# A change to a kernel

A Trainium2 kernel in raw Bass. Each change is traced through the code before it is run; then its result is given, and at the end why.

## The inputs

From the reference program:

~~~python
kernel_name = 'mk_seq_preln_d1_jaxref_r8_c625b3'
~~~

The reference program's inputs, by name, type and shape:

~~~text
L0_attn_x: float32 [4, 1024, 256]
L0_attn_Wqa: float32 [256, 64]
L0_attn_Wqb: float32 [64, 3072]
L0_attn_Wkva: float32 [256, 128]
L0_attn_Wkvb: float32 [64, 4096]
L0_attn_Wout: float32 [2048, 256]
L0_ffn_gate_w: float32 [64, 256]
L0_ffn_mask_up_w: float32 [8, 256, 8]
L0_ffn_gate_proj_w: float32 [8, 176, 256]
L0_ffn_up_proj_w: float32 [8, 176, 256]
L0_ffn_down_proj_w: float32 [8, 256, 176]
L0_ffn_inv_map: int32 [8, 8]
~~~

## The kernel

This version passes the check below. Parts that the changes do not touch are left out, as marked.

~~~python
import numpy as np
import concourse.bass as bass
from concourse import mybir
from contextlib import ExitStack
F32 = mybir.dt.float32
F32R = mybir.dt.float32r
BF16 = mybir.dt.bfloat16
I32 = mybir.dt.int32
ALU = mybir.AluOpType
ACT = mybir.ActivationFunctionType
AX = mybir.AxisListType
B, N, D = 4, 1024, 256
H, NOPE, VD, ROPE = 16, 128, 128, 64
QH = NOPE + ROPE
RANK = 64
P = 128
KC = D // P
NT = N // P
PAIRS = H // 2
# ... lines 20 to 22 left out
G, GS, I, E, TOPK = 8, 8, 176, 64, 8
GI = G * I
MC = GI // P
GU = 2 * I
QC = 512
NC2 = N // QC
PW = [[(4 * c + j + 1) * P for j in range(4)] for c in range(NC2)]
# ... lines 30 to 33 left out
WQ = 2 * P
def mm(nc, out, lhsT, rhs, start, stop):
    return nc.tensor.matmul(out, lhsT, rhs, start=start, stop=stop, skip_group_check=True)
# ... lines 37 to 45 left out
def attention_prepare(nc, t, ins):
    with ExitStack() as ctx:
        def sb(name, shape, dt=F32):
            return ctx.enter_context(nc.sbuf_tensor(name, shape, dt))
        def sem(name):
            return ctx.enter_context(nc.semaphore(name))
# ... lines 52 to 58 left out
        stats, aggr = sb("stats", [P, B, NT, 6]), sb("aggr", [P, 2, NT, 2])
        vareps, rstd = sb("vareps", [P, 2, NT]), sb("rstd", [P, 2, NT])
# ... lines 61 to 122 left out
        TENSOR = [TX(2, 1, 0), TX(2, 0, 0), TX(2, 0, 1), TX(2, 1, 1), PJ(2, 0, "q"), PJ(2, 0, "k"),
# ... lines 124 to 155 left out
        def before(b, n=1):
# ... lines 157 to 160 left out
        def bank(x):
# ... lines 162 to 232 left out
        def _(pe):
# ... lines 234 to 266 left out
            job = {"xT_ps": transpose_x, "proj_ps": project, "values_ps": transpose_values, "prod_ps": products}
# ... lines 268 to 273 left out
        def _(act):
# ... lines 275 to 322 left out
            job = {"in_high": in_high, "x_normal": normalize, "xT_high": input_high, "xq_high": query_input,
# ... lines 324 to 328 left out
        def _(dve):
# ... lines 330 to 341 left out
            def input_low(x):
                _, b, k, g = x
                to = (slice(None), turn(b) % 2, k, slice(g * QC, (g + 1) * QC))
# ... lines 345 to 386 left out
            job = {"in_low": in_low, "stats_done": statistics, "xT_low": input_low, "xq_low": query_low,
# ... lines 388 to 392 left out
        def _(pool):
# ... lines 394 to 408 left out
            def key_low(x):
# ... lines 410 to 412 left out
                return nc.gpsimd.tensor_tensor(t.kTl[:, b % 2, cols], rot1[:, c, :], t.kTh[:, b % 2, cols].bitcast(F32),
                                               ALU.subtract)
            job = {"scale_ready": scale, "k_added": key_sum, "k_low": key_low}
            nc.gpsimd.memset(minus_half[:], -0.5)
            for x in POOL:
# ... lines 418 to 423 stand in the diff
    t.hl_sign, t.eid = sb("hl_sign", [P, 2]), sb("eid", [P, 2])
    t.inv_raw = sb("inv_raw", [P, t.words * E], I32)
    t.inv_f, t.inv_n, t.onehot = sb("inv_f", [P, E]), sb("inv_n", [P, E]), sb("onehot", [P, 2, E])
    t.x2 = [sb("x2_0", [P, HT, D])]
    t.stats, t.aggr, t.rstd = sb("f_stats", [P, HT, 6]), sb("f_aggr", [P, HT, 2]), sb("f_rstd", [P, HT])
# ... lines 429 to 431 left out
    t.mass = sb("mass", [P, 2, HT, G])
    t.spot_v = Spots(sb("f_spot_v", [1, 64]))
    t.lg, t.sc, t.rest, t.wsel = (t.mask[:, k * HT * E:(k + 1) * HT * E].rearrange("p (t e) -> p t e", e=E)
                                  for k in range(4))
# ... lines 436 to 443 stand in the diff
    t.gw_h, t.gw_l = sem("gate_w_high"), sem("gate_w_low")
    t.st1, t.st2, t.ve, t.rs = sem("f_stats_done"), sem("f_aggr_done"), sem("f_vareps_done"), sem("f_rstd_done")
    t.xn_ready, t.xT_ps, t.xT_h, t.xT_l = sem("f_xn_ready"), sem("f_xT_ps"), sem("f_xT_h"), sem("f_xT_l")
    t.lg_ps, t.lg_sub, t.lg_exp, t.w_sel = sem("logits_ps"), sem("logits_shifted"), sem("logits_exp"), sem("w_selected")
# ... lines 448 to 458 stand in the diff
    nc.sync.dma_start(t.gw_raw[:], ins["gate_w"]).then_inc(t.r_loaded, 16)
    nc.sync.dma_start(t.hl_sign[:], ins["hl_sign"]).then_inc(t.r_loaded, 16)
    nc.sync.dma_start(t.eid[:], ins["eid"]).then_inc(t.r_loaded, 16)
    nc.sync.dma_start(t.inv_raw[:], ins["inv_map"].partition_broadcast(P)).then_inc(t.r_loaded, 16)
def router_weights_high(nc, t):
    nc.scalar.wait_ge(t.r_loaded, 16 * 4)
    nc.scalar.copy(t.gw[:, :, 0, :], t.gw_raw[:]).then_inc(t.gw_h, 1)
def router_weights_low(nc, t):
    nc.vector.wait_ge(t.gw_h, 1)
    nc.vector.tensor_tensor(t.gw[:, :, 1, :], t.gw_raw[:], t.gw[:, :, 0, :].bitcast(F32), ALU.subtract).then_inc(t.gw_l, 1)
def router_tensor(nc, t, H, part, bank):
    pe = nc.tensor
    if part in (0, 1):
# ... lines 472 to 515 left out
    if part in (0, 1):
# ... lines 517 to 530 left out
def router_vector(nc, t, H, part, bank):
# ... lines 532 to 549 left out
    elif part in (1, 2):
# ... lines 551 to 569 left out
    elif part == 5:
# ... lines 571 to 574 left out
        dve.tensor_tensor(t.wsel, t.sc, t.rest, ALU.subtract).then_inc(t.w_sel, 1)
    elif part == 6:
# ... lines 577 to 579 left out
        dve.tensor_reduce(out=t.mass[:, H % 2].rearrange("p t g -> p (t g)"), in_=fl, axis=AX.X, op=ALU.add)
        step(dve.tensor_scalar(lgf, fl, 0.0, -1.0e9, ALU.is_equal, ALU.mult))
        step(dve.tensor_tensor(lgf, fl, lgf, ALU.add))
        step(dve.tensor_reduce(out=t.r8[:], in_=lgf, axis=AX.X, op=ALU.max))
        dve.tensor_tensor(lgf, lgf, t.r8[:].unsqueeze(2).to_broadcast([P, HT * G, GS]), ALU.subtract)\
            .then_inc(t.fl_sub, 1)
    else:
        scf = t.sc.rearrange("p t (g s) -> p (t g) s", s=GS)
        dve.wait_ge(t.fl_exp, H + 1)
        step(dve.tensor_reduce(out=t.r8[:], in_=scf, axis=AX.X, op=ALU.add))
        step(dve.reciprocal(t.r8[:], t.r8[:]))
        step(dve.tensor_tensor(scf, scf, t.r8[:].unsqueeze(2).to_broadcast([P, HT * G, GS]), ALU.mult))
        dve.tensor_copy(t.soft_h[:], scf).then_inc(t.soft_rdy, 1)
        dve.wait_ge(t.soft_rdy, 4 * H + 1)
        dve.tensor_copy(t.sst.rearrange("p m (r h s) -> p m r h s", r=2, h=2)[:, :, :, 0, :],
                        t.soft_h[:].bitcast(F32).unsqueeze(2).to_broadcast([P, HT * G, 2, GS])).then_inc(t.soft_rdy, 1)
        for r in range(2):
            dve.tensor_tensor(t.sst[:, :, (2 * r + 1) * GS:(2 * r + 2) * GS], scf, t.soft_h[:].bitcast(F32),
                              ALU.subtract).then_inc(t.soft_rdy, 1)
# ... lines 599 to 610 left out
def router_root(nc, t, H):
    pool = nc.gpsimd
    pool.wait_ge(t.st2, HT * (H + 1))
# ... lines 614 to 622 stand in the diff
        def sb(name, shape, dt=F32):
            return ctx.enter_context(nc.sbuf_tensor(name, shape, dt))
# ... lines 625 to 635 stand in the diff
        linv_b = sb("linv_b", [P, 2, QC])
        banks = ctx.enter_context(nc.psum_tensor("aps", [P, 8, 512], F32))
        sps = banks[:, 0:4, :].rearrange("p b n -> p (b n)")
        tps = banks[:, 4:7, :]
        ops = banks[:, 7, :]
        wq_loaded = [sem("wq_even_loaded"), sem("wq_odd_loaded")]
# ... lines 642 to 648 stand in the diff
        l_inv, l_rep, l_ps, l_sb = (sem("rowsums_inverted"), sem("inverses_repeated"), sem("inverses_ps"),
                                    sem("inverses_sb"))
        t_ready, pv_done = sem("pT_ready"), sem("pv_done")
# ... lines 652 to 656 left out
        x2_v = t.x2_dram.rearrange("b (t p) d -> b p t d", p=P)
        def Q(c, a):
            return ("q", c, a)
# ... lines 660 to 663 left out
        def T(c, kb, a):
            return ("t", c, kb, a)
        def PV(c, first, count):
            return ("p", c, first, count)
        def Y(c, i):
            return ("y", c, i)
# ... lines 670 to 673 left out
        def OUT(c, kb, a):
            return ("out", c, kb, a)
# ... lines 676 to 683 left out
        def INV(c):
            return ("inv", c)
        def REP(c):
            return ("rep", c)
        def LOUT(c):
            return ("lout", c)
        def O(c):
            return ("o", c)
        def OHIGH(c):
            return ("ohigh", c)
        def OLOW(c):
            return ("olow", c)
        def ACC(c, i):
            return ("acc", c, i)
        TENSOR = [T(1, 1, 0), T(1, 3, 1), S(0, 1, 0), S(0, 0, 0), S(0, 1, 2), T(1, 0, 1), S(0, 0, 2), Q(1, 1),
# ... lines 699 to 718 left out
        BANK = {S(0, 1, 0): 1, S(0, 0, 0): 2, S(0, 1, 2): 3, S(0, 0, 2): 0, Q(1, 1): 1, L(1): 2, Y(0, 0): 3,
                S(0, 0, 1): 0, S(0, 1, 1): 1, S(0, 1, 3): 2, S(0, 0, 3): 3, Q(1, 0): 0, Q(0, 1): 1,
                S(1, 1, 2): 2, Q(0, 0): 0, L(0): 1, S(1, 0, 3): 2, S(1, 0, 0): 0, S(1, 1, 0): 2, S(1, 0, 2): 0,
                S(1, 0, 1): 2, Y(0, 1): 0, Y(1, 0): 1, S(1, 1, 1): 2, S(1, 1, 3): 0, Y(1, 1): 2}
# ... lines 723 to 736 stand in the diff
        def age(x):
            if x[0] in ("q", "rot", "add", "high", "low"):
# ... lines 739 to 749 left out
        TS = [x for x in TENSOR if x[0] == "t"]
# ... lines 751 to 767 left out
        def count(x, r):
            return COUNT[KIND[x[0]], x, r]
# ... lines 770 to 797 left out
        def _(sp):
            def load_wq(pair):
                sp.dma_start(t.wqs[:, pair % 2].bitcast(F32), t.wq_dram[pair % PAIRS]).then_inc(wq_loaded[pair % 2], 16)
            def half(v, c):
                return v[:, 4 * c:4 * c + 4, :]
            sp.dma_start(mask[:, N - P:N], ins["mask"]).then_inc(mask_loaded, 16)
            for pair in (0, 1):
                sp.dma_start(t.wq_dram[pair], t.wqs[:, pair].bitcast(F32)).then_inc(wq_kept[pair], 16)
            for c in range(NC2):
                sp.dma_start(half(acc, c), half(x_v[0], c)).then_inc(acc_loaded[c], 16)
            for r in range(1, B * PAIRS + 1):
                if r + 1 < B * PAIRS and r % PAIRS != 1 or r == 1:
                    sp.wait_ge(q_ps, max(count(Q(1, a), r - 1) for a in range(2)))
# ... lines 811 to 816 stand in the diff
                    sp.wait_ge(q_ps, max(count(Q(1, a), r - 1) for a in range(2)))
                    if q == 0:
                        load_router(nc, t, ins)
# ... lines 820 to 827 stand in the diff
                    b = r // PAIRS
                    if b < B:
                        sp.wait_ge(q_ps, max(count(Q(1, a), r) for a in range(2)))
                        load_wq(r + 2)
# ... lines 832 to 839 stand in the diff
                        sp.wait_ge(s_ready, count(SS[-1], r - 1))
                        sp.wait_ge(q_ps, max(count(Q(1, a), r - 1) for a in range(2)))
                        for n, keys in enumerate((t.kTh, t.kTl, t.xq)):
                            sp.dma_start(keys[:, p, :].bitcast(F32), t.kq_dram[b - 1, :, n, :]).then_inc(keys_loaded[p], 16)
                        sp.wait_ge(pv_done, count([x for x in PVS if x[1] == 1][-1], r))
                        sp.dma_start(t.v32[:, p], t.v_dram[b - 1]).then_inc(keys_loaded[p], 16)
        @block.tensor
        def _(pe):
            def run(r):
# ... lines 849 to 862 left out
                def q_job(x):
# ... lines 864 to 873 left out
                def s_job(x):
# ... lines 875 to 890 left out
                def l_job(x):
# ... lines 892 to 897 left out
                def t_job(x):
# ... lines 899 to 910 left out
                def pv_job(x):
                    _, c, first, n = x
# ... lines 913 to 929 left out
                def y_job(x):
# ... lines 931 to 940 left out
                def router_job(x):
                    part = x[1]
                    if part in (0, 1):
                        banks_free(Y(1, 0) if part == 0 else Y(0, 1))
# ... lines 945 to 951 stand in the diff
                run(r)
        @block.scalar
        def _(act):
            def run(r):
                def high_job(x):
                    _, c, a = x
                    pair = r + age(x)
                    act.wait_ge(q_add, count(Q(c, a), r))
                    if pair > 0:
                        act.wait_ge(s_ready, count([y for y in SS if y[1:3] == (c, a)][-1], pair - 1))
                    nc.scalar.copy(qh[:, a, c * QC:(c + 1) * QC], rot1[:, QS.index(Q(c, a)) % 2, :]).then_inc(q_high, 1)
# ... lines 963 to 971 left out
                def out_job(x):
# ... lines 973 to 978 left out
                    nc.scalar.copy(pT[:, k % PT_BUFS, s:QC], tps[:, k % 3, s:QC]).then_inc(t_sb["scalar"], 1)
                def lout_job(x):
# ... lines 981 to 984 left out
                    nc.scalar.copy(linv_b[:, c, :], sps[:, slot(L(c)):slot(L(c)) + QC]).then_inc(l_sb, 1)
                def ohigh_job(x):
                    _, c = x
                    act.wait_ge(o_sb, count(L(c), r))
                    if exists(L(c), r - 1):
                        act.wait_ge(y_ps, count(Y(c, 1), r + age(L(c))))
                    nc.scalar.copy(oh[:, c * QC:(c + 1) * QC], o32[:, c, :]).then_inc(o_high, 1)
# ... lines 992 to 998 stand in the diff
                    router_weights_high(nc, t)
# ... lines 1000 to 1002 left out
        def _(dve):
            def run(r):
# ... lines 1005 to 1046 left out
                def acc_job(x):
# ... lines 1048 to 1050 left out
                    if pair % PAIRS == 0:
                        dve.wait_ge(acc_loaded[c], 16 * (pair // PAIRS + 1))
                    dve.wait_ge(y_ps, count(Y(c, i), r))
                    nc.vector.tensor_tensor(acc[:, tiles, :].rearrange("p t d -> p (t d)"),
                                            sps[:, slot(Y(c, i)):slot(Y(c, i)) + 2 * D],
                                            acc[:, tiles, :].rearrange("p t d -> p (t d)"), ALU.add).then_inc(y_added, 1)
                if r == BODIES[0]:
                    nc.vector.memset(t.spot_v.tensor[:], 0.0)
                    nc.vector.memset(mask[:, 0:N - P], 0.0)
                    dve.wait_ge(mask_loaded, 16)
                def router_job(x):
                    part = x[1]
# ... lines 1063 to 1074 stand in the diff
                    router_experts(nc, t)
                    router_weights_low(nc, t)
                    router_vector(nc, t, 0, 0, None)
# ... lines 1078 to 1080 left out
        def _(pool):
            def run(r):
                def add_job(x):
                    _, c, a = x
                    k = QS.index(Q(c, a)) % 2
                    pool.wait_ge(q_rot, count(Q(c, a), r))
                    nc.gpsimd.tensor_tensor(rot1[0:64, k, :], rot1[0:64, k, :], rot2[:, k, :], ALU.add).then_inc(q_add, 1)
# ... lines 1088 to 1094 left out
                def rep_job(x):
# ... lines 1096 to 1100 left out
                    nc.gpsimd.tensor_tensor(lrep[:].rearrange("p j (a n) -> p a j n", a=2),
                                            linv[:, c].unsqueeze(3).to_broadcast([P, 2, 4, 64]),
                                            ones[:].unsqueeze(2).unsqueeze(3).to_broadcast([P, 2, 4, 64]),
                                            ALU.mult).then_inc(l_rep, 1)
                def olow_job(x):
# ... lines 1106 to 1108 left out
                    nc.gpsimd.tensor_tensor(ol[:, cols], o32[:, c, :], oh[:, cols].bitcast(F32),
                                            ALU.subtract).then_inc(o_low, 1)
                job = {"add": add_job, "low": low_job, "rep": rep_job, "olow": olow_job}
                for x in body(POOL, r):
                    job[x[0]](x)
# ... lines 1114 to 1120 stand in the diff
            nc.gpsimd.memset(t.minus_half[:], -0.5)
            for r in BODIES:
                run(r)
def ffn(nc, t, ins, out):
    TILES, HALVES = B * NT, 2 * B
    GB = 5
    with ExitStack() as ctx:
        def sb(name, shape, dt=F32):
# ... lines 1129 to 1160 stand in the diff
                 5: (0, "after 1"), 6: (0, "after 3")}
        ACT_AT = {0: (-4, "after silus"), 1: (-4, "before high"), 2: (-3, "after silus"), 3: (-2, "before silus"),
                  4: (-1, "after silus"), 5: (0, "first"), 6: (0, "before silus")}
        DVE_AT = {0: (-5, "after sum"), 1: (-4, "after sum"), 2: (-4, "after sum"), 3: (-3, "before gates"),
                  4: (-3, "after sum"), 5: (-2, "first"), 6: (-2, "after sum"), 7: (-1, "after sum")}
        @block.sync
        def _(sp):
            def half(v, H, tiles=slice(0, HT)):
                first = H % 2 * HT
                return v[H // 2][:, first + tiles.start:first + tiles.stop, :]
            def load(H):
                sp.dma_start(x2[H % 3][:], half(x2_v, H)).then_inc(x_loaded[H % 3], 16)
# ... lines 1173 to 1182 stand in the diff
                    sp.wait_ge(x_stored[H % 3], 16 * (H // 3 + 1))
                    load(H + 3)
            last = HALVES - 1
            for tiles in (slice(0, 2), slice(2, 3), slice(3, 4)):
                store(last, tiles)
            for s in range(3):
# ... lines 1189 to 1205 stand in the diff
                n = i * G + g
                if i % HT == 0 and g == 0:
# ... lines 1208 to 1243 left out
            def parts(i, position):
                for part, (offset, place) in PE_AT.items():
# ... lines 1246 to 1252 stand in the diff
                    down(i - 1, 0)
                gate_up(i, 1)
                parts(i, "after 1")
# ... lines 1256 to 1261 left out
                    transposes(i - 1, 2)
                if i > 0:
# ... lines 1264 to 1270 stand in the diff
                    down(i - 1, 2)
                gate_up(i, 5)
# ... lines 1273 to 1280 left out
            transposes(last, 2)
            down(last, 1)
# ... lines 1283 to 1295 stand in the diff
                nc.scalar.copy(dh[:, m.start:m.stop, :], raw_d[:, m.start:m.stop, :]).then_inc(d_h, 1)
            def silus(i, q):
                act.wait_ge(gu_ps, 2 * i + q + 1)
                for g in range(4 * q, 4 * q + 4):
                    n = i * G + g
                    nc.scalar.activation(sg[:, n % GB, :], banks[:, n % GB, 0:I], ACT.Silu).then_inc(silu_done, 1)
            def high(i, q):
# ... lines 1303 to 1308 left out
            def parts(i, position):
                for part, (offset, place) in ACT_AT.items():
# ... lines 1311 to 1358 stand in the diff
                    dve.wait_ge(silu_done, n + 1)
                    nc.vector.scalar_tensor_tensor(out=act_sb[:, i % 2, g * I:(g + 1) * I], in0=banks[:, n % GB, I:GU],
                                                   scalar=t.mass[:, i // HT % 2, i % HT, g:g + 1], in1=sg[:, n % GB, :],
                                                   op0=ALU.mult, op1=ALU.mult).then_inc(a_ready, 1)
            def low(i, q):
                dve.wait_ge(aT_h, 3 * i + q + 1)
                m = blocks(q)
                nc.vector.tensor_tensor(aTl[:, i % 2, m.start:m.stop, :].rearrange("p m n -> p (m n)"),
                                        at_bank[:, 0:len(m) * P],
                                        aTh[:, i % 2, m.start:m.stop, :].rearrange("p m n -> p (m n)").bitcast(F32),
                                        ALU.subtract).then_inc(aT_l, 1)
            def add_up(i):
                dve.wait_ge(y_ps, i + 1)
                tile = x2[i // HT % 3][:, i % HT, :]
                nc.vector.tensor_tensor(tile, y_bank, tile, ALU.add).then_inc(o_ready, 1)
            def parts(i, position):
                for part, (offset, place) in DVE_AT.items():
# ... lines 1376 to 1385 stand in the diff
                    low(i - 1, 1)
                    low(i - 1, 2)
                parts(i, "before gates")
                gates(i, 0)
                if i > 0:
# ... lines 1391 to 1397 stand in the diff
                gates(i, 1)
                if i == 0:
                    down_low(2)
            last = TILES - 1
            low(last, 1)
            low(last, 2)
# ... lines 1404 to 1426 stand in the diff
    with ExitStack() as ctx:
        t = Shared()
        t.wq_dram = nc.dram_tensor("wq_scratch", [PAIRS, P, 2, WQ], F32, kind="Internal").ap()
        t.kq_dram = nc.dram_tensor("keys_scratch", [2, P, 3, N], F32, kind="Internal").ap()
        t.v_dram = nc.dram_tensor("values_scratch", [2, P, NT, RANK], F32, kind="Internal").ap()
        t.x2_dram = nc.dram_tensor("x2_scratch", [B, N, D], F32, kind="Internal").ap()
        t.ident = ctx.enter_context(nc.sbuf_tensor("ident", [P, P], F32))
        def shared(name, shape, dt=F32):
            return ctx.enter_context(nc.sbuf_tensor(name, shape, dt))
        def sem(name):
            return ctx.enter_context(nc.semaphore(name))
        with nc.sbuf_tensor("raw_numbers", [P, 10 * N], F32) as raw:
            t.early_x = [raw[:, 2 * N * k:2 * N * (k + 1)] for k in range(2)]
# ... lines 1440 to 1445 stand in the diff
        t.cosT, t.mask, t.rot1 = shared("cosT", [P, N]), shared("mask_row", [P, N]), shared("rot1", [P, 2, QC])
        router_state(t, ins, shared, sem)
# ... lines 1448 to 1456 stand in the diff
def constants():
    j = np.arange(ROPE // 2)
# ... lines 1459 to 1470 left out
def kernel(L0_attn_x, L0_attn_Wqa, L0_attn_Wqb, L0_attn_Wkva, L0_attn_Wkvb, L0_attn_Wout, L0_ffn_gate_w,
# ... lines 1472 to 1495 left out
    arrays["mask_up_w"] = np.tile(arrays["mask_up_w"].transpose(1, 0, 2).reshape(KC, P, G, GS).transpose(1, 0, 2, 3),
# ... lines 1497 to 1500 left out
    ins, feed = {}, {}
    for k, v in arrays.items():
        ins[k] = nc.dram_tensor(f"in_{k}", v.shape, mybir.dt.from_np(v.dtype), kind="ExternalInput").ap()
# ... lines 1504 to 1508 left out
~~~

## The check

Each version is built for the chip and then run in the instruction-level simulator with its race detector on. The run must end, and the outputs must be finite and agree with the reference within bounds. A version can fail by a data race, a semaphore race, a deadlock, NaN or inf, wrong values, a read of memory that it has not written, or a refusal by the build. The simulator fills memory that was never written with NaN and refuses most reads of bytes that still belong to an earlier tile. The race detector takes semaphore waits and drains, with what follows from them, as order. Queue order serves between TensorE's matmuls and transposes, except in the row-tile case below; on another engine it does not order a compute instruction's write after an earlier compute instruction's read, whatever the distance. It also counts as data races, when nothing orders them, two engines on one PSUM bank and 32-partition quadrant, reads included; two matmuls from different row tiles of one tiling mode into one bank and quadrant; and two Pool instructions in which different Q7 cores both read or both write the same 16 partitions, the cores being counted from each operand's start partition. A wait on an engine's compute instruction covers its earlier compute instructions. Most reads of SBUF or PSUM bytes last written under another tensor's name are refused, padding included.

## Change 1, to the kernel above

~~~diff
--- before.py
+++ after.py
@@ -418,6 +418,9 @@
                 job[x[0]](x).then_inc(DONE[x[0]], 1)
 HT, HN = NT // 2, N // 2
 PIECES = [(0, 1024), (1024, 2048), (2048, 2560), (2560, KC * 4 * GU)]
+FIRST_QUAD, SECOND_QUAD = (0, 2, 1, 3), (1, 0, 2, 3)
+EARLY_AT = 2 * 2 * WQ + N + 2 * PAIRS * D
+EARLY_WORDS = 4 * sum(PW[1]) + 2 * sum(PW[0])
 def router_state(t, ins, sb, sem):
     t.words = ins["inv_map"].shape[0] // E
     t.gw_raw, t.gw = sb("gw_raw", [P, KC, E]), sb("gw_high_low", [P, KC, 2, E], F32R)
@@ -436,8 +439,6 @@
     t.xn_first, t.xn_others = t.early_xn.rearrange("p (t d) -> p t d", d=D), t.cosT[:].rearrange("p (t d) -> p t d", d=D)
     t.sst = t.rot1[:].rearrange("p a (m s) -> p (a m) s", s=32)
     t.xTh, t.xTl, t.sT = t.qh, t.ql, t.xq
-    for q in range(2):
-        t.raw[q].append(t.v32[:, q].rearrange("p t c -> p (t c)")[:, 0:PIECES[3][1] - PIECES[3][0]])
     t.gu_loaded = [sem(f"experts_{q}_loaded") for q in range(2)]
     t.r_loaded, t.chain, t.steps = sem("router_loaded"), sem("f_dve_chain"), 0
     t.x2_loaded = [sem(f"f_x_loaded_{k}") for k in range(3)]
@@ -448,11 +449,55 @@
     t.wT_ps, t.wT_sb = sem("wselT_ps"), sem("wselT_sb")
     t.fl_ps, t.fl_sub, t.fl_exp = sem("flat_ps"), sem("flat_shifted"), sem("flat_exp")
     t.soft_rdy, t.sT_ps, t.sT_rdy = sem("soft_ready"), sem("sT_ps"), sem("sT_ready")
+    t.first_high, t.first_low = sem("first_quad_high"), sem("first_quad_low")
+    t.mu_loaded, t.x2_stored = sem("mask_up_loaded"), sem("x2_stored")
+    t.mw_ps, t.mw_h, t.mw_signed, t.mw_rdy = sem("mw_ps"), sem("mw_high"), sem("mw_signed"), sem("mw_ready")
+def early_experts(nc, t):
+    with ExitStack() as ctx:
+        def sb(name, shape, dt=F32):
+            return ctx.enter_context(nc.sbuf_tensor(name, shape, dt))
+        t.wth, t.wtl = [], []
+        for q in range(2):
+            t.wth.append(sb(f"wth_{q}", [P, KC * 4 * GU], F32R))
+            t.wtl.append(sb(f"wtl_{q}", [P, KC * 4 * GU], F32R))
+            t.x2.append(sb(f"x2_{q + 1}", [P, HT, D]))
+        t.mu4, t.mws = sb("mu4", [P, KC, G, 4 * GS]), sb("mws", [P, GU])
+        t.mwh, t.mw = sb("mwh", [P, 2, GU], F32R), sb("mw", [P, 2, GU], F32R)
+    t.raw[0].append(t.raw_third)
+    for q in range(2):
+        t.raw[q].append(t.v32[:, q].rearrange("p t c -> p (t c)")[:, 0:PIECES[3][1] - PIECES[3][0]])
 def half_cols(H):
     return slice(H % 2 * HN, (H % 2 + 1) * HN)
 def load_experts(nc, t, ins, q, pieces):
     for (a, b), raw in list(zip(PIECES, t.raw[q]))[pieces]:
         nc.sync.dma_start(raw, ins["gate_up"][q, :, a:b]).then_inc(t.gu_loaded[q], 16)
+def columns(w, g, k):
+    first = (k * 4 + g % 4) * GU
+    return w[g // 4][:, first:first + GU]
+def mask_products(nc, t, q, bank):
+    nc.tensor.wait_ge(t.mu_loaded, 16)
+    for n, (k, part) in enumerate([(k, part) for k in range(KC) for part in (t.wth, t.wtl)]):
+        for gg in range(4):
+            g = 4 * q + gg
+            last = mm(nc, bank[32 * gg:32 * gg + 32, 0:GU], t.mu4[:, k, g, :], columns(part, g, k).bitcast(F32),
+                      n == 0, n == 3)
+    last.then_inc(t.mw_ps, 1)
+def mask_high(nc, t, q, bank):
+    nc.scalar.wait_ge(t.mw_ps, q + 1)
+    nc.scalar.copy(t.mwh[:, q, :], bank[:, 0:GU]).then_inc(t.mw_h, 1)
+def mask_low(nc, t, q, bank):
+    nc.vector.wait_ge(t.mw_h, q + 1)
+    nc.vector.tensor_scalar(t.mws[:], t.mwh[:, q, :].bitcast(F32), t.hl_sign[:, 0:1], None, ALU.mult)\
+        .then_inc(t.mw_signed, 1)
+    nc.vector.wait_ge(t.mw_signed, q + 1)
+    nc.vector.scalar_tensor_tensor(out=t.mw[:, q, :], in0=bank[:, 0:GU], scalar=t.hl_sign[:, 1:2], in1=t.mws[:],
+                                   op0=ALU.mult, op1=ALU.add).then_inc(t.mw_rdy, 1)
+def split_first_quad(nc, t, n):
+    (a, b), raw = PIECES[n], t.raw[0][n]
+    nc.gpsimd.wait_ge(t.gu_loaded[0], 16 * len(PIECES))
+    nc.gpsimd.tensor_copy(t.wth[0][:, a:b], raw).then_inc(t.first_high, 1)
+    nc.gpsimd.wait_ge(t.first_high, FIRST_QUAD.index(n) + 1)
+    nc.gpsimd.tensor_tensor(t.wtl[0][:, a:b], raw, t.wth[0][:, a:b].bitcast(F32), ALU.subtract).then_inc(t.first_low, 1)
 def load_router(nc, t, ins):
     nc.sync.dma_start(t.x2[0][:], t.x2_dram.rearrange("b (t p) d -> b p t d", p=P)[0][:, 0:HT, :])\
         .then_inc(t.x2_loaded[0], 16)
@@ -614,9 +659,10 @@
     pool.tensor_scalar(t.vareps[:], t.aggr[:, :, 1], EPS, None, ALU.add).then_inc(t.ve, 1)
     pool.wait_ge(t.ve, H + 1)
     pool.tensor_tensor(t.rstd[:], t.vareps[:], t.minus_half[:], ALU.pow).then_inc(t.rs, 1)
-def router_norm(nc, t, i):
-    nc.gpsimd.wait_ge(t.rs, 1)
-    nc.gpsimd.tensor_scalar(t.xn_first[:, i, :], t.x2[0][:, i, :], t.aggr[:, i, 0:1], t.rstd[:, i:i + 1], ALU.subtract,
+def router_norm(nc, t, H, i):
+    nc.gpsimd.wait_ge(t.rs, H + 1)
+    to = t.xn_others if H else t.xn_first
+    nc.gpsimd.tensor_scalar(to[:, i, :], t.x2[H % 3][:, i, :], t.aggr[:, i, 0:1], t.rstd[:, i:i + 1], ALU.subtract,
                             ALU.mult).then_inc(t.xn_ready, 1)
 def attention(nc, t, ins):
     with ExitStack() as ctx:
@@ -625,11 +671,12 @@
         def sem(name):
             return ctx.enter_context(nc.semaphore(name))
         qh, ql, rot1, mask = t.qh, t.ql, t.rot1, t.mask
-        probs = [sb("probs0", [P, 1, 2, sum(PW[0])]), sb("probs1", [P, 2, 2, sum(PW[1])])]
+        probs = [None, sb("probs1", [P, 2, 2, sum(PW[1])])]
+        probs[0] = sb("probs0", [P, 1, 2, sum(PW[0])])
+        acc = sb("acc", [P, NT, D])
         pT = sb("pT", [P, PT_BUFS, QC])
         o32 = sb("o32", [P, NC2, QC])
         oh, ol = sb("oh", [P, N], F32R), sb("ol", [P, N], F32R)
-        acc = sb("acc", [P, NT, D])
         rot2 = sb("rot2", [64, 2, QC])
         nmax, lsum, linv = sb("nmax", [P, 2, 2, 4]), sb("lsum", [P, 2, 2, 4]), sb("linv", [P, 2, 2, 4])
         lrep, ones = sb("lrep", [P, 4, P]), sb("ones", [P, 1])
@@ -642,7 +689,7 @@
         wq_kept = [sem("wq_0_kept"), sem("wq_1_kept")]
         keys_loaded = [sem("keys_even_loaded"), sem("keys_odd_loaded")]
         acc_loaded = [sem("x_first_half_loaded"), sem("x_second_half_loaded")]
-        x2_stored, mask_loaded = sem("x2_stored"), sem("mask_loaded")
+        x2_stored, mask_loaded = t.x2_stored, sem("mask_loaded")
         q_ps, q_rot, q_add, q_high, q_split = (sem("q_ps"), sem("q_rotated"), sem("q_added"), sem("q_high"),
                                                sem("q_split"))
         s_ready, m_ready, e_done = sem("scores_ready"), sem("max_ready"), sem("exp_done")
@@ -723,14 +770,17 @@
         def R(part):
             return ("router", part)
         LAST = B * PAIRS
+        MASK, STATS = ("mask",), ("stats",)
         TENSOR_LAST = [R(0), R(1), T(1, 1, 0), T(1, 3, 1), T(1, 0, 1), T(1, 3, 0), L(1), T(1, 2, 0), T(1, 1, 1), R(2),
                        Y(0, 0), Y(0, 1), T(1, 2, 1), T(1, 0, 0), T(1, 7, 0), T(1, 4, 0), PV(1, 0, 4), T(1, 7, 1),
-                       T(1, 6, 0), T(1, 5, 1), T(1, 4, 1), T(1, 5, 0), T(1, 6, 1), PV(1, 4, 4), R(3), R(4), Y(1, 0),
+                       T(1, 6, 0), T(1, 5, 1), T(1, 4, 1), T(1, 5, 0), T(1, 6, 1), R(3), PV(1, 4, 4), R(4), MASK, Y(1, 0),
                        Y(1, 1)]
-        VECTOR_LAST = [INV(1), R(1), R(2), ACC(0, 0), ACC(0, 1), R(3), R(4), R(5), O(1), R(6), ACC(1, 0), ACC(1, 1), R(7)]
+        VECTOR_LAST = [INV(1), R(1), R(2), STATS, ACC(0, 0), ACC(0, 1), R(3), R(4), R(5), O(1), R(6), MASK, ACC(1, 0),
+                       ACC(1, 1)]
         SCALAR_LAST = [R(0), R(1), OUT(1, 1, 0), OUT(1, 3, 1), OUT(1, 0, 1), OUT(1, 3, 0), LOUT(1), OUT(1, 2, 0),
                        OUT(1, 1, 1), OUT(1, 2, 1), OUT(1, 0, 0), OUT(1, 7, 0), OUT(1, 4, 0), R(2), OUT(1, 7, 1),
-                       OUT(1, 6, 0), OUT(1, 5, 1), OUT(1, 4, 1), OUT(1, 5, 0), OUT(1, 6, 1), R(3), OHIGH(1), R(4)]
+                       OUT(1, 6, 0), OUT(1, 5, 1), OUT(1, 4, 1), OUT(1, 5, 0), OUT(1, 6, 1), R(3), OHIGH(1), MASK,
+                       R(4)]
         POOL_NORM = {REP(1): 0, LOW(1, 1): 1, REP(0): 2, LOW(1, 0): 3}
         def router_bank(part):
             return banks[:, BANK[Y(0, 1) if part in (1, 3, 4) else Y(1, 0)], :]
@@ -811,6 +861,13 @@
                     if r <= 2:
                         sp.wait_ge(wq_kept[r - 1], 16)
                     load_wq(r + 1)
+                if r == LAST - 1:
+                    sp.wait_ge(q_ps, max(count(Q(1, a), r - 1) for a in range(2)))
+                    load_experts(nc, t, ins, 0, slice(2, 3))
+                    sp.wait_ge(t_ready, count([x for x in TS if x[1] == 1][-1], r))
+                    sp.dma_start(t.x2[1][:], x2_v[0][:, HT:2 * HT, :]).then_inc(t.x2_loaded[1], 16)
+                    sp.wait_ge(t_ready, count([x for x in TS if x[1] == 0][-1], r))
+                    sp.dma_start(t.mu4[:], ins["mask_up_w"]).then_inc(t.mu_loaded, 16)
                 if r in (LAST - PAIRS, LAST):
                     q = r // PAIRS - 3
                     sp.wait_ge(s_ready, count(SS[-1], r - 1))
@@ -820,8 +877,6 @@
                         load_experts(nc, t, ins, 0, slice(0, 2))
                     else:
                         load_experts(nc, t, ins, 1, slice(0, 3))
-                        sp.wait_ge(t.xT_ps, KC)
-                        load_experts(nc, t, ins, 0, slice(2, 3))
                     sp.wait_ge(pv_done, count([x for x in PVS if x[1] == 1][-1], r))
                     load_experts(nc, t, ins, q, slice(3, 4))
                 if r % PAIRS == 0:
@@ -832,8 +887,8 @@
                     for c in range(NC2):
                         sp.wait_ge(y_added, count(Y(c, 1), r))
                         sp.dma_start(half(x2_v[b - 1], c), half(acc, c)).then_inc(x2_stored, 16)
-                        sp.wait_ge(x2_stored, 16 * (2 * (b - 1) + c + 1))
                         if b < B:
+                            sp.wait_ge(x2_stored, 16 * (2 * (b - 1) + c + 1))
                             sp.dma_start(half(acc, c), half(x_v[b], c)).then_inc(acc_loaded[c], 16)
                     if b + 1 in (2, 3):
                         p = (b + 1) % 2
@@ -945,7 +1000,11 @@
                     if part == 3:
                         pe.wait_ge(y_added, count(Y(0, 1), r))
                     router_tensor(nc, t, 0, part, router_bank(part))
-                job = {"q": q_job, "s": s_job, "l": l_job, "t": t_job, "p": pv_job, "y": y_job, "router": router_job}
+                def mask_job(x):
+                    pe.wait_ge(t.first_low, len(PIECES))
+                    mask_products(nc, t, 0, banks[:, 5, :])
+                job = {"q": q_job, "s": s_job, "l": l_job, "t": t_job, "p": pv_job, "y": y_job, "router": router_job,
+                       "mask": mask_job}
                 for x in TENSOR_LAST if r == LAST else body(TENSOR, r):
                     job[x[0]](x)
             for r in BODIES:
@@ -992,7 +1051,9 @@
                 job = {"high": high_job, "exp": exp_job, "out": out_job, "lout": lout_job, "ohigh": ohigh_job}
                 def router_job(x):
                     router_scalar(nc, t, 0, x[1], router_bank(x[1]))
-                job["router"] = router_job
+                def mask_job(x):
+                    mask_high(nc, t, 0, banks[:, 5, :])
+                job["router"], job["mask"] = router_job, mask_job
                 for x in SCALAR_LAST if r == LAST else body(SCALAR, r):
                     job[x[0]](x)
                 if r == LAST - 2:
@@ -1063,12 +1124,14 @@
                     if part == 1:
                         dve.wait_ge(s_ready, count(SS[-1], r - 1))
                         dve.wait_ge(m_ready, count(SS[-1], r - 1))
-                    if part == 7:
-                        dve.wait_ge(q_split, max(count(Q(1, a), r - 1) for a in range(2)))
                     router_vector(nc, t, 0, part, {1: router_bank(0), 2: router_bank(1), 3: router_bank(2),
                                                    6: router_bank(4)}.get(part))
+                def stats_job(x):
+                    router_vector(nc, t, 1, 0, None)
+                def mask_job(x):
+                    mask_low(nc, t, 0, banks[:, 5, :])
                 job = {"max": max_job, "rot": rot_job, "out": out_job, "inv": inv_job, "o": o_job, "acc": acc_job,
-                       "router": router_job}
+                       "router": router_job, "stats": stats_job, "mask": mask_job}
                 for x in VECTOR_LAST if r == LAST else body(VECTOR, r):
                     job[x[0]](x)
                 if r == LAST - 2:
@@ -1114,7 +1177,17 @@
                     if r == LAST - 1 and x in POOL_NORM:
                         if POOL_NORM[x] == 0:
                             pool.wait_ge(q_ps, max(count(Q(1, a), LAST - PAIRS - 1) for a in range(2)))
-                        router_norm(nc, t, POOL_NORM[x])
+                        router_norm(nc, t, 0, POOL_NORM[x])
+                    if r == LAST - 1 and x == OLOW(1):
+                        pool.wait_ge(t_ready, count([y for y in TS if y[1] == 1][-1], r))
+                        for n in FIRST_QUAD[0:2]:
+                            split_first_quad(nc, t, n)
+                    if r == LAST and x == REP(1):
+                        for n in FIRST_QUAD[2:]:
+                            split_first_quad(nc, t, n)
+                        router_root(nc, t, 1)
+                        for i in range(HT):
+                            router_norm(nc, t, 1, i)
                 if r == LAST - 2:
                     router_root(nc, t, 0)
             nc.gpsimd.memset(ones[:], 1.0)
@@ -1129,32 +1202,25 @@
             return ctx.enter_context(nc.sbuf_tensor(name, shape, dt))
         def sem(name):
             return ctx.enter_context(nc.semaphore(name))
-        raw_d = sb("raw_down", [P, MC, D])
-        wth, wtl = sb("wth", [P, 2, KC * 4 * GU], F32R), sb("wtl", [P, 2, KC * 4 * GU], F32R)
+        raw_d, act_sb = sb("raw_down", [P, MC, D]), sb("act_sb", [P, 2, GI])
+        sb("filler", [P, EARLY_AT - 2 * GI - MC * D])
+        sb("early", [P, EARLY_WORDS])
         dh, dl = sb("dh", [P, MC, D], F32R), sb("dl", [P, MC, D], F32R)
-        mu4 = sb("mu4", [P, KC, G, 4 * GS])
-        mwh, mws = sb("mwh", [P, 2, GU], F32R), sb("mws", [P, 2, GU])
-        mw = sb("mw", [P, 2, GU], F32R)
-        x2 = t.x2 + [sb(f"x2_{k}", [P, HT, D]) for k in (1, 2)]
-        t.x2 = x2
+        wth, wtl, x2 = t.wth, t.wtl, t.x2
         sg = sb("sg", [P, GB, I])
-        act_sb = sb("act_sb", [P, 2, GI])
         aTh, aTl = sb("aTh", [P, 2, MC, P], F32R), sb("aTl", [P, 2, MC, P], F32R)
         banks = ctx.enter_context(nc.psum_tensor("fps", [P, 8, 512], F32))
         at_bank, y_bank, r_bank = banks[:, 5, :], banks[:, 6, 0:D], banks[:, 7, :]
-        mu_loaded, down_loaded = sem("mask_up_loaded"), sem("down_loaded")
+        down_loaded = sem("down_loaded")
         gu_h, gu_lv, gu_lp = sem("gate_up_high"), sem("gate_up_low_by_vector"), sem("gate_up_low_by_pool")
         d_h, d_l = sem("down_high"), sem("down_low")
-        mw_ps, mw_h, mw_signed, mw_rdy = sem("mw_ps"), sem("mw_high"), sem("mw_signed"), sem("mw_ready")
+        mw, mw_rdy = t.mw, t.mw_rdy
         x_loaded, x_stored = t.x2_loaded, [sem(f"f_x_stored_{k}") for k in range(3)]
         gu_ps, silu_done, a_ready = sem("gate_up_ps"), sem("silu_done"), sem("a_ready")
         aT_ps, aT_h, aT_l, y_ps, o_ready = sem("aT_ps"), sem("aT_high"), sem("aT_low"), sem("y_ps"), sem("out_ready")
         block = ctx.enter_context(nc.Block())
         x2_v = t.x2_dram.rearrange("b (t p) d -> b p t d", p=P)
         out_v = out.rearrange("b (t p) d -> b p t d", p=P)
-        def columns(w, g, k):
-            first = (k * 4 + g % 4) * GU
-            return w[:, g // 4, first:first + GU]
         def blocks(q):
             return range(4 * q, min(4 * q + 4, MC))
         PE_AT = {0: (-4, "after 4"), 1: (-4, "after 6"), 2: (-3, "after 1"), 3: (-2, "after 3"), 4: (-2, "after 4"),
@@ -1173,10 +1239,9 @@
             def store(H, tiles=slice(0, HT)):
                 sp.wait_ge(o_ready, HT * H + tiles.stop)
                 sp.dma_start(half(out_v, H, tiles), x2[H % 3][:, tiles, :]).then_inc(x_stored[H % 3], 16)
-            sp.dma_start(mu4[:], ins["mask_up_w"]).then_inc(mu_loaded, 16)
+            load(2)
+            sp.wait_ge(t.x2_stored, 16 * 2 * B)
             sp.dma_start(raw_d[:], ins["down"].rearrange("(m p) d -> p m d", p=P)).then_inc(down_loaded, 16)
-            load(1)
-            load(2)
             for H in range(HALVES - 1):
                 store(H)
                 if H + 3 < HALVES:
@@ -1189,17 +1254,6 @@
                 sp.wait_ge(x_stored[s], 16 * (len(range(s, HALVES, 3)) + (2 if last % 3 == s else 0)))
         @block.tensor
         def _(pe):
-            def mask_products(q):
-                if q == 0:
-                    pe.wait_ge(mu_loaded, 16)
-                pe.wait_ge(gu_lv, 3 * q + 3)
-                pe.wait_ge(gu_lp, q + 1)
-                for n, (k, part) in enumerate([(k, part) for k in range(KC) for part in (wth, wtl)]):
-                    for gg in range(4):
-                        g = 4 * q + gg
-                        last = mm(nc, banks[32 * gg:32 * gg + 32, 5 + q, 0:GU], mu4[:, k, g, :],
-                                  columns(part, g, k).bitcast(F32), n == 0, n == 3)
-                last.then_inc(mw_ps, 1)
             def tok_of(i):
                 return slice(i % NT * P, (i % NT + 1) * P)
             def gate_up(i, g):
@@ -1246,7 +1300,6 @@
                     H = (i - offset) // HT
                     if (i - offset) % HT == 0 and 0 <= H < HALVES and place == position and (H > 0 or offset == 0):
                         router_tensor(nc, t, H, part, r_bank)
-            mask_products(0)
             for i in range(TILES):
                 gate_up(i, 0)
                 if i > 0:
@@ -1264,7 +1317,9 @@
                     down(i - 1, 1)
                 soft(i, 0)
                 if i == 0:
-                    mask_products(1)
+                    pe.wait_ge(gu_lv, 2)
+                    pe.wait_ge(gu_lp, 2)
+                    mask_products(nc, t, 1, banks[:, 6, :])
                 gate_up(i, 4)
                 parts(i, "after 4")
                 if i > 0:
@@ -1283,13 +1338,11 @@
             down(last, 2)
         @block.scalar
         def _(act):
-            def gate_up_high(q):
-                act.wait_ge(t.gu_loaded[q], 16 * len(PIECES))
-                for (a, b), raw in zip(PIECES, t.raw[q]):
-                    nc.scalar.copy(wth[:, q, a:b], raw).then_inc(gu_h, 1)
-            def mask_high(q):
-                act.wait_ge(mw_ps, q + 1)
-                nc.scalar.copy(mwh[:, q, :], banks[:, 5 + q, 0:GU]).then_inc(mw_h, 1)
+            def second_quad_high():
+                act.wait_ge(t.gu_loaded[1], 16 * len(PIECES))
+                for n in SECOND_QUAD:
+                    (a, b), raw = PIECES[n], t.raw[1][n]
+                    nc.scalar.copy(wth[1][:, a:b], raw).then_inc(gu_h, 1)
             def down_high(q):
                 act.wait_ge(down_loaded, 16)
                 m = blocks(q)
@@ -1311,48 +1364,40 @@
                     H = (i - offset) // HT
                     if (i - offset) % HT == 0 and 0 <= H < HALVES and place == position and (H > 0 or offset == 0):
                         router_scalar(nc, t, H, part, r_bank)
-            gate_up_high(0)
-            gate_up_high(1)
-            mask_high(0)
+            second_quad_high()
             for i in range(TILES):
                 parts(i, "first")
-                if i == 0:
-                    down_high(0)
                 if i > 0:
                     high(i - 1, 1)
                     high(i - 1, 2)
                 parts(i, "before silus")
+                silus(i, 0)
+                if i == 0:
+                    down_high(0)
+                    mask_high(nc, t, 1, banks[:, 6, :])
+                parts(i, "after silus")
                 if i == 0:
                     down_high(1)
-                silus(i, 0)
+                parts(i, "before high")
                 if i == 0:
-                    mask_high(1)
                     down_high(2)
-                parts(i, "after silus")
-                parts(i, "before high")
                 high(i, 0)
                 silus(i, 1)
             high(TILES - 1, 1)
             high(TILES - 1, 2)
         @block.vector
         def _(dve):
-            def gate_up_low(q):
-                for n, ((a, b), raw) in enumerate(zip(PIECES[:3], t.raw[q])):
-                    dve.wait_ge(gu_h, 4 * q + n + 1)
-                    nc.vector.tensor_tensor(wtl[:, q, a:b], raw, wth[:, q, a:b].bitcast(F32), ALU.subtract)\
+            def second_quad_low():
+                for n in (0, 2):
+                    (a, b), raw = PIECES[n], t.raw[1][n]
+                    dve.wait_ge(gu_h, SECOND_QUAD.index(n) + 1)
+                    nc.vector.tensor_tensor(wtl[1][:, a:b], raw, wth[1][:, a:b].bitcast(F32), ALU.subtract)\
                         .then_inc(gu_lv, 1)
             def down_low(q):
                 dve.wait_ge(d_h, q + 1)
                 m = blocks(q)
                 nc.vector.tensor_tensor(dl[:, m.start:m.stop, :], raw_d[:, m.start:m.stop, :],
                                         dh[:, m.start:m.stop, :].bitcast(F32), ALU.subtract).then_inc(d_l, 1)
-            def mask_low(q):
-                dve.wait_ge(mw_h, q + 1)
-                nc.vector.tensor_scalar(mws[:, q, :], mwh[:, q, :].bitcast(F32), t.hl_sign[:, 0:1], None, ALU.mult)\
-                    .then_inc(mw_signed, 1)
-                dve.wait_ge(mw_signed, q + 1)
-                nc.vector.scalar_tensor_tensor(out=mw[:, q, :], in0=banks[:, 5 + q, 0:GU], scalar=t.hl_sign[:, 1:2],
-                                               in1=mws[:, q, :], op0=ALU.mult, op1=ALU.add).then_inc(mw_rdy, 1)
             def gates(i, q):
                 for g in range(4 * q, 4 * q + 4):
                     n = i * G + g
@@ -1376,10 +1421,8 @@
                     H = (i - offset) // HT
                     if (i - offset) % HT == 0 and 0 < H < HALVES and place == position:
                         router_vector(nc, t, H, part, r_bank)
-            gate_up_low(0)
-            mask_low(0)
-            gate_up_low(1)
-            router_vector(nc, t, 1, 0, None)
+            router_vector(nc, t, 0, 7, None)
+            second_quad_low()
             for i in range(TILES):
                 parts(i, "first")
                 if i > 0:
@@ -1391,7 +1434,7 @@
                     add_up(i - 1)
                 parts(i, "after sum")
                 if i == 0:
-                    mask_low(1)
+                    mask_low(nc, t, 1, banks[:, 6, :])
                     down_low(0)
                     down_low(1)
                 low(i, 0)
@@ -1404,23 +1447,18 @@
             add_up(last)
         @block.gpsimd
         def _(pool):
-            def gate_up_low(q):
-                (a, b), raw = PIECES[3], t.raw[q][3]
-                pool.wait_ge(gu_h, 4 * q + 4)
-                nc.gpsimd.tensor_tensor(wtl[:, q, a:b], raw, wth[:, q, a:b].bitcast(F32), ALU.subtract).then_inc(gu_lp, 1)
-            def norm(H):
-                pool.wait_ge(t.rs, H + 1)
+            def second_quad_low():
+                for n in (1, 3):
+                    (a, b), raw = PIECES[n], t.raw[1][n]
+                    pool.wait_ge(gu_h, SECOND_QUAD.index(n) + 1)
+                    nc.gpsimd.tensor_tensor(wtl[1][:, a:b], raw, wth[1][:, a:b].bitcast(F32), ALU.subtract)\
+                        .then_inc(gu_lp, 1)
+            second_quad_low()
+            for H in range(2, HALVES):
+                router_root(nc, t, H)
                 pool.wait_ge(t.xT_ps, 2 * H)
                 for i in range(HT):
-                    nc.gpsimd.tensor_scalar(t.xn_others[:, i, :], x2[H % 3][:, i, :], t.aggr[:, i, 0:1], t.rstd[:, i:i + 1],
-                                            ALU.subtract, ALU.mult).then_inc(t.xn_ready, 1)
-            gate_up_low(0)
-            gate_up_low(1)
-            for H in range(1, HALVES):
-                if H == 1:
-                    pool.wait_ge(t.xn_ready, HT)
-                router_root(nc, t, H)
-                norm(H)
+                    router_norm(nc, t, H, i)
 class Shared:
     pass
 def build(nc, ins, out):
@@ -1440,6 +1478,7 @@
             t.early_xn = raw[:, 8 * N:9 * N]
             t.raw = [[raw[:, (4 + q) * N:(5 + q) * N], raw[:, (6 + q) * N:(7 + q) * N],
                       raw[:, (8 + q) * N + HN:(9 + q) * N]] for q in range(2)]
+            t.raw[0].pop()
         t.qh, t.ql = shared("qh", [P, 2, N], F32R), shared("ql", [P, 2, N], F32R)
         t.kTh, t.kTl = shared("kTh", [P, 2, N], F32R), shared("kTl", [P, 2, N], F32R)
         t.xq, t.v32 = shared("xq", [P, 2, N], F32R), shared("v32", [P, 2, NT, RANK])
@@ -1448,9 +1487,12 @@
         with ExitStack() as at:
             def sb(name, shape, dt=F32):
                 return at.enter_context(nc.sbuf_tensor(name, shape, dt))
+            with nc.sbuf_tensor("raw_third", [P, 2 * WQ], F32) as raw:
+                t.raw_third = raw[:]
             t.wqs = sb("wqs", [P, 2, 2, WQ], F32R)
             t.sinT = sb("sinT", [64, N])
             t.w2h, t.w2l = sb("w2h", [P, PAIRS, D], F32R), sb("w2l", [P, PAIRS, D], F32R)
+            early_experts(nc, t)
             attention_prepare(nc, t, ins)
             attention(nc, t, ins)
         ffn(nc, t, ins, out)
~~~

### Trace

1. Hunks in order.
- New constants; `router_state` loses the `v32` append and gains eight semaphores.
- `early_experts` names `wth`, `wtl`, `x2_1`, `x2_2`, `mu4`, `mws`, `mwh`, `mw` over space that attention uses later. The mask helpers become global, and `split_first_quad` is new on Pool.
- `router_norm` takes H. `probs1`, `probs0` and `acc` are allocated first in attention.
- The LAST lists gain MASK and STATS, vector R(7) leaves, and PE R(3) moves ahead of `PV(1, 4, 4)`.
- Sync at r=31 loads `raw_third`, `x2[1]` and `mu4`; the last `x2_stored` wait moves to ffn.
- ffn is laid out with `filler` and `early`; its second quad is split over ACT, DVE and Pool.

2. Layout in words per partition. `wqs` 1024, `sinT` 1024 and `w2h`+`w2l` 4096 make 6144, which is EARLY_AT. From there: `wth_0` 0–2816, `wtl_0` –5632, `x2_1` –6656, `wth_1` –9472, `wtl_1` –12288, `x2_2` –13312, `mu4` –13824, `mws` –14176, `mwh` –14880, `mw` –15584. `probs1` has two buffers of 6656 (0–6656, 6656–13312), and `probs0` is 13312–15872. In ffn, `raw_d` 2816 + `act_sb` 2816 + `filler` 512 = 6144, then `early` 15872. The names therefore line up, and `early` is never written, so no foreign name lands on these bytes. ffn grows by 448 words; the full total cannot be formed from printed lines.

3. Is probs1 buffer 0 free when Pool and the DMA write it? T(1) is in TENSOR_LAST while S is not, so T(1) in run r serves pair r-1. Run 31 reads pair 30, buffer 0; run 32 reads pair 31, buffer 1. That `probs1` is indexed by pair parity lies in left-out lines, but its two buffers fit. Pool has `pool.wait_ge(t_ready, count([y for y in TS if y[1] == 1][-1], r))`, and sync the same before `x2[1]`. T(0) is absent from LAST, so `probs0` dies with run 31's T(0), which sync awaits before `mu4`.

4. `raw_third` covers words 0–512, exactly `wqs` slot 0. Its last pair is 30. The existing `load_wq(r + 1)` guard, Q(1) of r-1, shows that Q(1) of run p is the last read of pair p. At r=31 sync waits for Q(1) of run 30. Pair 31 sits in slot 1, and no later even load exists. Closed.

5. List indices: `t.raw[0]` is popped to two, then `raw_third` and v32 are appended, giving four in PIECES order. Issues on `gu_loaded[0]`: two and one at r=24, one at r=31, total 64. Pool waits 64, so all have landed. `FIRST_QUAD` (0,2,1,3) gives `first_high` waits 1,2,3,4 in issue order, and each low part follows its own high part.

6. Can Pool stall for ever? OLOW(1) in run 31 follows PV(1), which needs all T(1), so the added wait adds no cycle. In LAST the split follows REP(1), so L(1) has its inverses. Then `router_root(nc, t, 1)` needs `st2` 8, from STATS behind vector R(2), which needs PE R(0), R(1) and ACT R(0), R(1). None of those needs a later Pool job. STATS needs `x2[1]`, issued at r=31.

7. Removed `pool.wait_ge(t.xn_ready, HT)`: root(1) overwrites `rstd`, read by norm(0). Pool order alone would not serve. Norm(0) feeds PE R(0), whose output feeds DVE R(1); STATS comes after and increments `st2`, which root(1) awaits. The chain also orders the rewriting of `aggr`. The inner waits of part 0 are left out.

8. Norm(1) writes `xn_others`, the `cosT` bytes, during attention now. The rotations reading `cosT` end in run 31, since LAST has no Q or rotation on PE or DVE. Pool's `add_job` waited on `q_rot` for each of them. Ordered.

9. MASK on PE writes bank 5, one of the three transpose banks. Could an OUT copy still be reading it? Both PVs come before MASK and consume every pT block, so PE has waited for those copies (`pv_job` itself is left out). Four outputs at partitions 0, 32, 64, 96 are separate quadrants, all from K=128, so no row-tile clash. ACT reads after `mw_ps`, DVE after `mw_h`. The DVE multiply-add has one PSUM tensor.

10. LAST cycle: PE R(3) needs `w_sel` from DVE R(5), placed before O(1), so not behind PV(1,4,4). ACT R(3) follows its OUTs. PE R(4) needs ACT R(3); PE MASK needs `first_low` 4; ACT MASK comes after R(3) and OHIGH; DVE R(6) needs PE R(4), then MASK. Y(1,0) needs OHIGH and OLOW, both ahead or independent. No loop. ACT R(4) after MASK waits only on DVE R(6), which precedes DVE's MASK.

11. The mask's own operands: `hl_sign` is covered through `gw_h`, whose increment follows `r_loaded` 64. `mwh`, `mws` and `mw` lie in dead `probs0`, after `mw_ps`. `mws` is reused for q=1 in the next Block, whose change separates the q=0 read.

12. The deferred `x2_stored` wait: the last two stores still read `acc` (22016–24064), which ffn's `dh` overlaps. `dh` is written after `down_loaded`, and that DMA is issued after `sp.wait_ge(t.x2_stored, 16 * 2 * B)`; 8 stores give 128. `load(2)` precedes it but reads batch 1, whose stores were awaited at r=16, and writes dead `x2_2`.

13. ffn splits: SECOND_QUAD (1,0,2,3) gives Pool waits 1 and 4, DVE 2 and 3. Totals `gu_lv` 2 and `gu_lp` 2 match PE's waits. Quad 0 needs no wait in ffn, PE having met `first_low` 4. Raw piece 2 of q=1 is `xq[:, 1, HN:]`, second-half columns; `sT` reaches those with H=1 at i=4, after PE's quad-1 waits.

14. ffn order at i=0. DVE part 7 needs `fl_exp` from attention; dropping its `q_split` wait on `rot1` is safe across Blocks. ACT runs silus, `down_high(0)`, mask_high, part 0, `down_high(1)`, part 1, `down_high(2)`. DVE's parts 1 and 2 come before its mask_low as before, and ACT's parts precede none of what they need: PE part 0 follows `gate_up(0,4)`, part 1 follows gate 6, whose banks `gates(0,0)` frees. DVE `down_low(1)` awaits ACT only. No cycle shows; the soft and gate waits are left out.

15. Pool from H=2 waits `xT_ps` 4 before reusing `xn_others`, which is H=1's KC added to H=0's.

16. No fault was followed to the end. The riskiest new access is Pool's early write of `wth_0` over `probs1` buffer 0, closed by the `t_ready` wait at OLOW(1); next is bank 5, closed by PV before MASK. The forecast is a pass, with remaining doubt in left-out waits.

Verdict before the run: it passes the check (chance of passing: 77 in 100).

### Result

The version passed the check.

## Why change 1 passed

A near version read memory that it had not written, or went out of bounds:

~~~text
RuntimeError: Attempt to read data for psum tensor fps (id: 3) accessed memory that's potentially conflicting with
  - aps (line 675, 
~~~

From that version to this one (the hunks that bear on the fault; 4 others are left out):

~~~diff
--- before.py
+++ after.py
@@ -451,5 +451,6 @@
     t.soft_rdy, t.sT_ps, t.sT_rdy = sem("soft_ready"), sem("sT_ps"), sem("sT_ready")
     t.first_high, t.first_low = sem("first_quad_high"), sem("first_quad_low")
-    t.mu_loaded, t.mw_ps, t.x2_stored = sem("mask_up_loaded"), sem("mw_ps"), sem("x2_stored")
+    t.mu_loaded, t.x2_stored = sem("mask_up_loaded"), sem("x2_stored")
+    t.mw_ps, t.mw_h, t.mw_signed, t.mw_rdy = sem("mw_ps"), sem("mw_high"), sem("mw_signed"), sem("mw_ready")
 def early_experts(nc, t):
     with ExitStack() as ctx:
@@ -482,4 +483,14 @@
                       n == 0, n == 3)
     last.then_inc(t.mw_ps, 1)
+def mask_high(nc, t, q, bank):
+    nc.scalar.wait_ge(t.mw_ps, q + 1)
+    nc.scalar.copy(t.mwh[:, q, :], bank[:, 0:GU]).then_inc(t.mw_h, 1)
+def mask_low(nc, t, q, bank):
+    nc.vector.wait_ge(t.mw_h, q + 1)
+    nc.vector.tensor_scalar(t.mws[:], t.mwh[:, q, :].bitcast(F32), t.hl_sign[:, 0:1], None, ALU.mult)\
+        .then_inc(t.mw_signed, 1)
+    nc.vector.wait_ge(t.mw_signed, q + 1)
+    nc.vector.scalar_tensor_tensor(out=t.mw[:, q, :], in0=bank[:, 0:GU], scalar=t.hl_sign[:, 1:2], in1=t.mws[:],
+                                   op0=ALU.mult, op1=ALU.add).then_inc(t.mw_rdy, 1)
 def split_first_quad(nc, t, n):
     (a, b), raw = PIECES[n], t.raw[0][n]
@@ -767,9 +776,10 @@
                        T(1, 6, 0), T(1, 5, 1), T(1, 4, 1), T(1, 5, 0), T(1, 6, 1), R(3), PV(1, 4, 4), R(4), MASK, Y(1, 0),
                        Y(1, 1)]
-        VECTOR_LAST = [INV(1), R(1), R(2), STATS, ACC(0, 0), ACC(0, 1), R(3), R(4), R(5), O(1), R(6), R(7), ACC(1, 0),
+        VECTOR_LAST = [INV(1), R(1), R(2), STATS, ACC(0, 0), ACC(0, 1), R(3), R(4), R(5), O(1), R(6), MASK, ACC(1, 0),
                        ACC(1, 1)]
         SCALAR_LAST = [R(0), R(1), OUT(1, 1, 0), OUT(1, 3, 1), OUT(1, 0, 1), OUT(1, 3, 0), LOUT(1), OUT(1, 2, 0),
                        OUT(1, 1, 1), OUT(1, 2, 1), OUT(1, 0, 0), OUT(1, 7, 0), OUT(1, 4, 0), R(2), OUT(1, 7, 1),
-                       OUT(1, 6, 0), OUT(1, 5, 1), OUT(1, 4, 1), OUT(1, 5, 0), OUT(1, 6, 1), R(3), OHIGH(1), R(4)]
+                       OUT(1, 6, 0), OUT(1, 5, 1), OUT(1, 4, 1), OUT(1, 5, 0), OUT(1, 6, 1), R(3), OHIGH(1), MASK,
+                       R(4)]
         POOL_NORM = {REP(1): 0, LOW(1, 1): 1, REP(0): 2, LOW(1, 0): 3}
         def router_bank(part):
@@ -1042,5 +1052,7 @@
                 def router_job(x):
                     router_scalar(nc, t, 0, x[1], router_bank(x[1]))
-                job["router"] = router_job
+                def mask_job(x):
+                    mask_high(nc, t, 0, banks[:, 5, :])
+                job["router"], job["mask"] = router_job, mask_job
                 for x in SCALAR_LAST if r == LAST else body(SCALAR, r):
                     job[x[0]](x)
@@ -1117,6 +1129,8 @@
                 def stats_job(x):
                     router_vector(nc, t, 1, 0, None)
+                def mask_job(x):
+                    mask_low(nc, t, 0, banks[:, 5, :])
                 job = {"max": max_job, "rot": rot_job, "out": out_job, "inv": inv_job, "o": o_job, "acc": acc_job,
-                       "router": router_job, "stats": stats_job}
+                       "router": router_job, "stats": stats_job, "mask": mask_job}
                 for x in VECTOR_LAST if r == LAST else body(VECTOR, r):
                     job[x[0]](x)
@@ -1193,5 +1207,5 @@
         sb("early", [P, EARLY_WORDS])
         dh, dl = sb("dh", [P, MC, D], F32R), sb("dl", [P, MC, D], F32R)
-        wth, wtl, mu4, mwh, mws, mw, x2 = t.wth, t.wtl, t.mu4, t.mwh, t.mws, t.mw, t.x2
+        wth, wtl, x2 = t.wth, t.wtl, t.x2
         sg = sb("sg", [P, GB, I])
         aTh, aTl = sb("aTh", [P, 2, MC, P], F32R), sb("aTl", [P, 2, MC, P], F32R)
@@ -1201,5 +1215,5 @@
         gu_h, gu_lv, gu_lp = sem("gate_up_high"), sem("gate_up_low_by_vector"), sem("gate_up_low_by_pool")
         d_h, d_l = sem("down_high"), sem("down_low")
-        mw_h, mw_signed, mw_rdy = sem("mw_high"), sem("mw_signed"), sem("mw_ready")
+        mw, mw_rdy = t.mw, t.mw_rdy
         x_loaded, x_stored = t.x2_loaded, [sem(f"f_x_stored_{k}") for k in range(3)]
         gu_ps, silu_done, a_ready = sem("gate_up_ps"), sem("silu_done"), sem("a_ready")
@@ -1331,7 +1344,4 @@
                     (a, b), raw = PIECES[n], t.raw[1][n]
                     nc.scalar.copy(wth[1][:, a:b], raw).then_inc(gu_h, 1)
-            def mask_high(q):
-                act.wait_ge(t.mw_ps, q + 1)
-                nc.scalar.copy(mwh[:, q, :], banks[:, 5 + q, 0:GU]).then_inc(mw_h, 1)
             def down_high(q):
                 act.wait_ge(down_loaded, 16)
@@ -1366,5 +1375,5 @@
                 if i == 0:
                     down_high(0)
-                    mask_high(1)
+                    mask_high(nc, t, 1, banks[:, 6, :])
                 parts(i, "after silus")
                 if i == 0:
@@ -1390,11 +1399,4 @@
                 nc.vector.tensor_tensor(dl[:, m.start:m.stop, :], raw_d[:, m.start:m.stop, :],
                                         dh[:, m.start:m.stop, :].bitcast(F32), ALU.subtract).then_inc(d_l, 1)
-            def mask_low(q):
-                dve.wait_ge(mw_h, q + 1)
-                nc.vector.tensor_scalar(mws[:], mwh[:, q, :].bitcast(F32), t.hl_sign[:, 0:1], None, ALU.mult)\
-                    .then_inc(mw_signed, 1)
-                dve.wait_ge(mw_signed, q + 1)
-                nc.vector.scalar_tensor_tensor(out=mw[:, q, :], in0=banks[:, 5 + q, 0:GU], scalar=t.hl_sign[:, 1:2],
-                                               in1=mws[:], op0=ALU.mult, op1=ALU.add).then_inc(mw_rdy, 1)
             def gates(i, q):
                 for g in range(4 * q, 4 * q + 4):
@@ -1420,6 +1422,5 @@
                     if (i - offset) % HT == 0 and 0 < H < HALVES and place == position:
                         router_vector(nc, t, H, part, r_bank)
-            router_vector(nc, t, 0, 8, None)
-            mask_low(0)
+            router_vector(nc, t, 0, 7, None)
             second_quad_low()
             for i in range(TILES):
@@ -1434,5 +1435,5 @@
                 parts(i, "after sum")
                 if i == 0:
-                    mask_low(1)
+                    mask_low(nc, t, 1, banks[:, 6, :])
                     down_low(0)
                     down_low(1)
~~~

The change moves the quad-0 mask products into attention's last run, where PE writes `banks[:, 5, :]` of the PSUM tensor `aps`. The place where it could most easily have broken is who reads that bank, and under which name. Here `mask_job` on ACT calls `mask_high(nc, t, 0, banks[:, 5, :])` and `mask_job` on DVE calls `mask_low(nc, t, 0, banks[:, 5, :])`, both inside attention, so the `aps` bytes are read as `aps`. Quad 1 is written and read in `ffn`, all through `banks[:, 6, :]` of `fps`.

The near version left the reads behind: in `ffn`, DVE called `mask_low(0)`, which waits for ACT's `mask_high(0)` (that call is not printed), and `mask_high` runs `nc.scalar.copy(mwh[:, q, :], banks[:, 5 + q, 0:GU])`, where `banks` is `fps`. The message says a read of `fps` met memory that conflicts with `aps`. It does not name the instruction; ACT's copy is the likely reader, since `mask_low(0)` waits for it through `mw_h`. The rule is the check's: most reads of bytes last written under another tensor's name are refused.

The two helpers become global, take the bank as an argument, and `MASK` enters `VECTOR_LAST` and `SCALAR_LAST`. For SBUF the mask tensors are allocated once in `early_experts` and carried on `t`, so `ffn` uses the same names.

On a chip. No chip run of this version is shown, and a pass in the simulator leaves that open.

The trace in hindsight. The forecast was right. Step 9 decided it: it follows PE, ACT and DVE on bank 5 inside attention with their waits, though it asks about collisions and never about the PSUM tensor's name, which is what broke the near version. Step 2 applied the name rule to SBUF only.

Step 2's sums recount: 6144 words ahead of `early`, 15872 in it, `mw` ending at 15584.

Step 11 holds: the three tensors lie at 13824–15584, within `probs0` (13312–15872), and their writes follow `mw_ps`, a PE increment that comes after PE's last T(0) in run 31.

Steps 3, 7, 9 and 14 rest partly on left-out lines. The pass settles those doubts for the simulator.

To carry over. When a matmul is moved from one phase into an earlier one that has its own PSUM tensor, check that every reader of that result moves too, or reads under the name it was written with, even where the bank number is the same.
